# A change to a kernel

A Trainium2 kernel in raw Bass for eight cores. Each change is traced through the code before it is run; then its result is given, and at the end why.

## The inputs

From the reference program:

~~~python
kernel_name = 'mk_hybrid_d1_jaxref_r8_91c56b'
~~~

The reference program's inputs, by name, type and shape, before any split over the cores:

~~~text
L0_attn_a_x: float32 [16, 256, 128]
L0_attn_a_W_attn: float32 [128, 384]
L0_attn_a_W_proj: float32 [128, 128]
L0_attn_b_W_in: float32 [128, 512]
L0_attn_b_conv_w: float32 [4, 1, 256]
L0_attn_b_conv_b: float32 [256]
L0_attn_b_W_x: float32 [256, 96]
L0_attn_b_W_dt: float32 [64, 256]
L0_attn_b_b_dt: float32 [256]
L0_attn_b_A_log: float32 [256, 16]
L0_attn_b_D: float32 [256]
L0_attn_b_W_out: float32 [256, 128]
L0_ffn_w_freq_real: float32 [128, 128]
L0_ffn_w_freq_imag: float32 [128, 128]
L0_ffn_bias: float32 [128]
~~~

## The kernel

This version passes the check below. Parts that the changes do not touch are left out, as marked.

~~~python
from contextlib import ExitStack
import numpy as np
import concourse.bass as bass
from concourse import mybir
F32 = mybir.dt.float32
BF16 = mybir.dt.bfloat16
ALU = mybir.AluOpType
ACT = mybir.ActivationFunctionType
AX = mybir.AxisListType
NCORES = 8
P = 128
B, T, C = 16 // NCORES, 256, 128
TT = T // P
NH, HS, NL = 16, 8, 64
NP = NH // 2
HH = NH // 2
POOLED = T // NL
NITER = 6
ZC = NL + HS
VC = 2 * HS
DI, DT = 256, 2
NS, RK, KC = 16, 64, 4
NQ = 2
NU = NS // NQ
PARTS = 3
NBC = 2 * PARTS * NS
IDLE = {"x": (9, 1), "xn": (8, 9), "K": (1, 0), "N": (2, 1), "Y0": (0, 0), "square": (0,) * 2 * NITER,
# ... lines 28 to 34 stand in the diff
    "PE": """
        x/0 x/1 xn/0 xn/1 landmarks/0 landmarks/1 v/0 K/0 K/1 v/1 N.0/0 N.1/0 N.0/1 N.1/1 NT.0/0 NT.1/0 sums/0 NT.0/1
        NT.1/1 N_values/0 sums/1 w/0 N_values/1 w/1 Y0/0 turn_weights/0 Y0/1 square.0/0 square.0/1 L.0/0 cube.0/0
        cube.0/1 square.1/0 fold_back/0 square.1/1 cube.1/0 cube.1/1 square.2/0 square.2/1 cube.2/0 cube.2/1
        fold_projections/0 square.3/0 square.3/1 cube.3/0 cube.3/1 square.4/0 LT.0/0 square.4/1 L.1/0 cube.4/0 L.0/1
        square.5/0 cube.4/1 LT.1/0 cube.5/0 square.5/1 LT.0/1 L_sums/0 L.1/1 L_values/0 proj/0 cube.5/1 f/0 LT.1/1
# ... lines 41 to 47 stand in the diff
        x/0 rstd0/0 x/1 xn/0 xn/1 landmarks/0 q/0 q/1 v/0 landmarks/1 K_exp/0 K_exp/1 v/1 N.0/0 N.1/0 NT.0/0 N.0/1
        N.1/1 NT.1/0 NT.0/1 NT.1/1 w/0 w/1 turn_weights/0 Yc.0/0 Yc.0/1 Yc.1/0 Yc.1/1 L_sub.0/0 Yc.2/0 Yc.2/1
        fold_back/0 Yc.3/0 Yc.3/1 Yc.4/0 fold_projections/0 Yc.4/1 LT.0/0 L_sub.1/0 Yc.5/0 LT.1/0 L_sub.0/1 Yc.5/1 L_sums/0
        LT.0/1 L_sub.1/1 proj/0 LT.1/1 L_sums/1 stats/0 norm/0 conv/0 res/0 x2T/0 v_gate/0 proj/1 res_gate/0 stats/1 delta/0
# ... lines 52 to 63 stand in the diff
        NT.0/1 sums/0 NT.1/1 w/0 sums/1 w/1 Y0/0 Y0/1 S.0/0 S.0/1 L.0/0 cube.0/0 L_sub.0/0 cube.0/1 S.1/0 S.1/1
        cube.1/0 cube.1/1 S.2/0 S.2/1 cube.2/0 cube.2/1 S.3/0 S.3/1 cube.3/0 cube.3/1 S.4/0 S.4/1 L.1/0 cube.4/0
        L_sub.1/0 L.0/1 S.5/0 L_sub.0/1 cube.4/1 cube.5/0 S.5/1 L_sums/0 L.1/1 L_values/0 L_sub.1/1 proj/0 cube.5/1
        ffn1/0 stats/0 norm/0 L_sums/1 conv/0 L_values/1 proj/1 u/0 ffn1/1 stats/1 sres/0 norm/1
# ... lines 68 to 74 stand in the diff
LN_MOST = 2.0 ** 62
YS = 11.0 / 16.0
Y_IN_S = -3.5 * YS
Y_IN_G = 27.0 / 32.0
SS_IN_Y = -0.25 / YS ** 3
def table_layout(*columns):
    at, tab = 0, {}
    for name, n in columns:
        tab[name] = (at, at + n)
        at += n
    return tab, at
TAB, TABW = table_layout(("ident", P), ("eps", 1), ("one", 1), ("qmask", HH), ("kmask", HH),
                         ("part1", 1), ("part2", 1), ("pick", 2 * NS), ("halfsum", P))
DFT, DFTW = table_layout(("cos", C), ("sin", C), ("nsin", C), ("icos", C), ("insin", C))
def shape_tables():
    tab, dft = np.zeros((P, TABW), np.float32), np.zeros((P, DFTW), np.float32)
    p = np.arange(P)
    def put(name, a):
        tab[:, TAB[name][0]:TAB[name][1]] = a
    def put_dft(name, a):
        dft[:, DFT[name][0]:DFT[name][1]] = a
    put("ident", np.eye(P))
    put("halfsum", (p[:, None] // NL == p[None, :] // NL) / YS)
    in_half = p[:, None] // HS % HH == np.arange(HH)[None, :]
# ... lines 99 to 106 left out
    put("pick", (r < NBC) & (r // (PARTS * NS) == n // NS) & (r % NS == n % NS))
    angle = 2 * np.pi * (np.outer(p, p) % C) / C
# ... lines 109 to 111 left out
    put_dft("icos", -0.5 * np.cos(angle) / C)
    put_dft("insin", 0.5 * np.sin(angle) / C)
    return tab, dft
def steps_of(engine):
    for word in ORDER[engine].split():
        step, b = word.split("/")
        step, _, n = step.partition(".")
# ... lines 119 to 126 left out
def hybrid_layer_kernel(nc, x, W_attn, W_proj, W_in, conv_w, conv_b, W_x, W_dt, b_dt, A_log, D, W_out,
                        w_re, w_im, bias, tab, dft, out):
    ctx = ExitStack()
    with ctx:
# ... lines 131 to 137 left out
        wqkv = sb("wqkv", [P, 3 * C])
        wproj = sb("wproj", [P, C])
# ... lines 140 to 155 left out
        wout = sb("wout", [P, DT, C])
# ... lines 157 to 159 left out
        ffnM = sb("ffnM", [P, C])
        foldedM = sb("foldedM", [P, 1 + DT, C])
        projM, outM = foldedM[:, 0, :], foldedM[:, 1:1 + DT, :]
        bias_b = sb("bias_b", [P, C])
# ... lines 164 to 169 left out
        SC = DT * NQ * T
# ... lines 171 to 176 left out
        ENT = [a.rearrange("p (q t m) -> p q t m", q=NP, t=TT) for a in part(NP * T)]
        ELT = [a.rearrange("p (t q m) -> p t q m", q=NP, t=TT) for a in part(NP * T)]
# ... lines 179 to 181 left out
        def scan_part():
            return [a.rearrange("p (k d n t) -> p k d n t", k=2, d=DT, n=NQ) for a in part(2 * SC)]
        dA, hst, hc = scan_part(), scan_part(), scan_part()
# ... lines 185 to 189 left out
        xin = sb("xin", [P, B, TT, C])
        xT = each("xT", [P, T])
        a_xn = each("a_xn", [P, TT, C])
# ... lines 193 to 195 left out
        v1 = each("v1", [P, TT, NH, VC])
# ... lines 197 to 208 left out
        x1b, x2, m_xn = (each(n, [P, TT, C]) for n in ("x1b", "x2", "m_xn"))
        x3b, x4 = x1b, m_xn
        x2T = each("x2T", [P, T])
        xpT = each("xpT", [P, KC - 1 + T])
        conv1 = each("conv1", [P, T])
        u, sres = each("u", [P, DT, T]), each("sres", [P, DT, T])
        spe, delta, du = each("spe", [P, DT, T]), each("delta", [P, DT, T]), each("du", [P, DT, T])
        bcf = each("bcf", [NBC, T])
        bch = each("bch", [NBC, T], BF16)
        bcs = each("bcs", [P, T], BF16)
        c_sb = each("c_sb", [P, 2, NQ, T])
        ym = each("ym", [P, DT, T])
        st0, mv0 = sb("st0", [P, B * TT, 6]), sb("mv0", [P, B * TT, 2])
        chains, rs0 = sb("chains", [P, 4 * B * TT, 9]), sb("rs0", [P, B * TT, 4])
        newton0 = chains[:, 0:B * TT, :]
        st = [None] + [each(f"st{n}", [P, TT, 6]) for n in (1, 2, 3)]
        mv = [None] + [each(f"mv{n}", [P, TT, 2]) for n in (1, 2, 3)]
        newton = [None] + [[chains[:, (B * n + b) * TT:(B * n + b + 1) * TT, :] for b in range(B)] for n in (1, 2, 3)]
        rs = [None] + [each(f"rs{n}", [P, TT, 4]) for n in (1, 2, 3)]
        PS = ctx.enter_context(nc.psum_tensor("PS", [P, 8, 512], F32))
        def banks(b, first, n=1):
            return PS[:, 4 * b + first:4 * b + first + n, :]
        def bank(b, k):
            return PS[:, 4 * b + k, :]
        def pairs(b):
            return banks(b, 2, 2).rearrange("p e (q m) -> p (e q) m", m=P)
        def first_column(j):
            return NL if j == NITER - 1 else 0
        def sem(name):
            return ctx.enter_context(nc.semaphore(name))
        once = """xT_ps xT_ready a_xn_ready a_xT_ps a_xT_ready xpool_ready lm_ps qz_ready klu_ready kz_ready
            k_ps k_ready q_ps q_ready v_ps v_ready K_ps K_sub K_exp K_ready cs_ps den_ready nv_ps w_ready Y0_ps
# ... lines 241 to 247 stand in the diff
        often = """N_ps N_max N_exp NT_ps NT_out NT_out_v Y_ready Yc_ready sq_ps S_ready G_ready cube_ps L_ps L_max L_sub L_exp
            LT_ps LT_out c_ps b_ps c_ready dA_ready dBu_ready h_ready hc_ready last_hc sum_ps""".split()
        E = {n: [sem(f"{n}{b}") for b in range(B)] for n in often}
        setup = """x_in tab_in qkv_in ffn_in mamba_in x_out newton_ready zeros_ready wconv_ready idle_ready
            turned_ps turned_sb folds_ps M_sb projM_ps projM_sb dt_sb""".split()
        I = {n: sem(n) for n in setup}
        NFFN, NMAMBA = 6, 9
        dve_link, act_link = Link(sem("dve_link")), Link(sem("act_link"))
        heads_go = sem("heads_go")
        block = ctx.enter_context(nc.Block())
        @block.sync
        def _(sp):
            sp.dma_start(xin[:, :, :, :], x.rearrange("b (t p) c -> p b t c", p=P)).then_inc(I["x_in"], 16)
            sp.dma_start(tb[:, :], tab).then_inc(I["tab_in"], 16)
            sp.dma_start(wqkv[:, :], W_attn).then_inc(I["qkv_in"], 16)
            for dst, src in ((df[:, :], dft), (wre[:, :], w_re), (wim[:, :], w_im), (wproj[:, :], W_proj),
                             (wout[:, :, :], W_out.rearrange("(t p) c -> p t c", p=P)),
                             (bias_b[:, :], bias.rearrange("(a c) -> a c", a=1).broadcast_to([P, C]))):
                sp.dma_start(dst, src).then_inc(I["ffn_in"], 16)
            for dst, src in ((wx[:, :, :], W_x.rearrange("(t p) r -> p t r", p=P)), (wdt[:, :], W_dt),
                             (win[:, :], W_in),
                             (convw_b[:, :, :], conv_w[:, :, 0:P].rearrange("k a d -> a k d").broadcast_to([P, KC, P])),
                             (negA[:, :, :], A_log.rearrange("(t p) n -> p t n", p=P))):
                sp.dma_start(dst, src).then_inc(I["mamba_in"], 16)
            sp.dma_start(taps[:, :], conv_w[:, :, P:DI].rearrange("k a p -> p (k a)"),
                         allow_slow_non_contiguous=True).then_inc(I["mamba_in"], 16)
            for dst, src in ((convb, conv_b), (bdt, b_dt), (dskip, D)):
                sp.dma_start(dst[:, :], src.rearrange("(t p) -> p t", p=P),
                             allow_slow_non_contiguous=True).then_inc(I["mamba_in"], 16)
            for b in range(B):
                sp.wait_ge(S["x4_ready"], b + 1)
# ... lines 279 to 281 left out
        def _(pe):
            def turn(dst, src, done):
                for t in range(TT):
                    mm = pe.transpose(dst[:, t * P:(t + 1) * P], src[:, t, :], ident)
                mm.then_inc(done, 1)
            def project(dst, *terms):
                for t in range(TT):
                    for n, (xT, w) in enumerate(terms):
                        mm = pe.matmul(dst[:, t * C:(t + 1) * C], xT[:, t * P:(t + 1) * P], w,
                                       start=(n == 0), stop=(n == len(terms) - 1))
                return mm
# ... lines 293 to 297 left out
            def turn_xn(b, _):
# ... lines 299 to 301 left out
                for k in range(2):
                    for t in range(TT):
                        mm = pe.transpose(bank(b, k)[:, t * P:(t + 1) * P], a_xn[b][:, t, :], ident)
                mm.then_inc(S["a_xT_ps"], 1)
            def landmarks(b):
# ... lines 307 to 309 left out
                for n in range(2):
                    mm = pe.matmul(bank(b, 2 + n)[:, 0:NL], wqkv[:, n * C:(n + 1) * C], xpool[b][:, :],
                                   start=True, stop=True)
                mm.then_inc(S["lm_ps"], 1)
            def k_rows(b):
                pe.wait_ge(S["a_xT_ready"], b + 1)
                pe.matmul(bank(b, 0)[:, 0:T], wqkv[:, C:2 * C], a_xT[b][:, :], start=True, stop=True
                          ).then_inc(S["k_ps"], 1)
            def q_rows(b):
                pe.matmul(bank(b, 1)[:, 0:T], wqkv[:, 0:C], a_xT[b][:, :], start=True, stop=True
                          ).then_inc(S["q_ps"], 1)
            def v_rows(b, _):
                pe.wait_ge(S["k_ready"], b + 1)
                project(bank(b, 0), (a_xT[b], wqkv[:, 2 * C:3 * C])).then_inc(S["v_ps"], 1)
            def half(s):
                return slice(s * NL, (s + 1) * NL)
# ... lines 326 to 349 left out
            def turn_N(b, j):
                pe.wait_ge(E["N_exp"][b], j + 1)
                for s in range(2):
                    for i in range(2):
                        for t in range(TT):
# ... lines 355 to 362 left out
            def N_values(b, _):
                pe.wait_ge(E["NT_out"][b], 2)
                pe.wait_ge(E["NT_out_v"][b], 2)
                for g in range(2):
                    for t in range(TT):
                        for c in range(4):
                            q = 4 * g + c
                            mm = pe.matmul(bank(b, 1)[32 * c:32 * c + 32, g * P:(g + 1) * P],
                                           v1[b][:, t, 2 * q:2 * q + 2, :], ENT[b][:, q, t, :],
                                           start=(t == 0), stop=(t == TT - 1))
# ... lines 373 to 378 left out
            def by_head(b, lhs, rhs, c0, done):
# ... lines 380 to 382 left out
                for s, q in order:
                    h = slice(s * NL, (s + 1) * NL)
                    mm = pe.matmul(pairs(b)[h, q, c0:ZC], lhs[b][h, q, 0:NL], rhs[b][h, q, c0:ZC],
                                   start=True, stop=True)
                mm.then_inc(done, 1)
# ... lines 388 to 399 left out
            def L_scores(b, t):
# ... lines 401 to 407 left out
                else:
                    pe.wait_ge(E["LT_out"][b], t)
                pe.sem_inc(heads_go, 1)
                for s in range(2):
                    h = slice(s * NL, (s + 1) * NL)
                    mm = pe.matmul(bank(b, s), qkT[b][h, 0, t * P:(t + 1) * P], kz[b][h, :, :], start=True, stop=True)
                mm.then_inc(E["L_ps"][b], 1)
            def turn_L(b, t):
# ... lines 416 to 418 left out
                mm.then_inc(E["LT_ps"][b], 1)
# ... lines 420 to 425 left out
            def L_sums(b, _):
                pe.wait_ge(E["LT_out"][b], TT)
# ... lines 428 to 432 left out
            def project_y(b, _):
# ... lines 434 to 436 left out
                for t in range(TT):
                    pe.matmul(bank(b, 2)[:, t * C:(t + 1) * C], xT[b][:, t * P:(t + 1) * P], ident,
                              start=(t == 0), stop=False)
                pe.wait_ge(S["yT_ready"], b + 1)
                for t in range(TT):
                    mm = pe.matmul(bank(b, 2)[:, t * C:(t + 1) * C], yT[b][:, t * P:(t + 1) * P], wproj[:, :],
                                   start=False, stop=(t == TT - 1))
                mm.then_inc(S["proj_ps"], 1)
            def first_ffn(b, _):
                pe.wait_ge(S["yT_ready"], b + 1)
                project(bank(b, 3), (xT[b], ffnM[:, :]), (yT[b], projM)).then_inc(S["f_ps"], 1)
# ... lines 448 to 471 left out
                pe.wait_ge(S["x2_ready"], b + 1)
                turn(bank(b, 1), x2[b], S["x2T_ps"])
            def delta_rows(b, _):
                pe.wait_ge(S["conv1_ready"], b + 1)
                keep_busy(bank(b, 0), IDLE["delta"][b])
                pe.wait_ge(S["u_ready"], b + 1)
                for e in range(DT):
                    for d in range(DT):
                        mm = pe.matmul(bank(b, 0)[:, e * T:(e + 1) * T], wxdt[:, d, e * P:(e + 1) * P], u[b][:, d, :],
                                       start=(d == 0), stop=(d == DT - 1))
                mm.then_inc(S["dt_ps"], 1)
            def bc_rows(b, _):
                pe.wait_ge(S["u_ready"], b + 1)
                pe.wait_ge(S["x2T_ready"], b + 1)
                for d in range(DT):
                    mm = pe.matmul(bank(b, 1)[0:NBC, 0:T], wbc[:, d, :, :, :], u[b][:, d, :],
                                   start=(d == 0), stop=(d == DT - 1))
                mm.then_inc(S["bc_ps"], 1)
            def pick(b, k, s):
                for n in range(NQ):
                    mm = pe.matmul(bank(b, 1)[:, n * T:(n + 1) * T], pick_s[:, s, NQ * k + n, :], bcs[b][:, :],
                                   start=True, stop=True)
                return mm
            def pick_b(b, k):
# ... lines 496 to 535 stand in the diff
                pe.wait_ge(I["mamba_in"], 16 * NMAMBA)
                pe.wait_ge(S["den_ready"], SPARE + 1)
                pe.wait_ge(S["w_ready"], SPARE + 1)
                pe.transpose(bank(SPARE, 1)[:, 0:P], wproj[:, :], ident)
                for d in range(DT):
                    pe.transpose(bank(SPARE, 1)[:, (1 + d) * P:(2 + d) * P], wout[:, d, :], ident)
                for d in range(DT):
                    pe.transpose(bank(SPARE, 0)[0:RK, (2 + d) * P:(3 + d) * P], wx[:, d, 0:RK], ident)
                re, im = bank(SPARE, 0)[:, 0:P], bank(SPARE, 0)[:, P:2 * P]
                pe.matmul(re, wre[:, :], wave("cos"), start=True, stop=False)
                pe.matmul(re, wim[:, :], wave("sin"), start=False, stop=True)
                pe.matmul(im, wim[:, :], wave("cos"), start=True, stop=False)
                pe.matmul(im, wre[:, :], wave("nsin"), start=False, stop=True).then_inc(I["turned_ps"], 1)
            def fold_back(b, _):
                pe.wait_ge(I["turned_sb"], 1)
                pe.matmul(bank(SPARE, 0)[:, 0:P], fT[:, 0, :], wave("icos"), start=True, stop=False)
                pe.matmul(bank(SPARE, 0)[:, 0:P], fT[:, 1, :], wave("insin"), start=False, stop=True
                          ).then_inc(I["folds_ps"], 1)
                for d in range(DT):
                    mm = pe.matmul(bank(SPARE, 1)[:, d * DI:(d + 1) * DI], wxT[:, d, :], wdt[:, :],
                                   start=True, stop=True)
                mm.then_inc(I["folds_ps"], 1)
            def fold_projections(b, _):
                pe.wait_ge(I["M_sb"], 1)
                pe.matmul(bank(SPARE, 0)[:, 0:P], wprojT, ffnM[:, :], start=True, stop=True)
                for d in range(DT):
                    mm = pe.matmul(bank(SPARE, 0)[:, (1 + d) * P:(2 + d) * P], woutT[:, d, :], ffnM[:, :],
# ... lines 563 to 572 left out
            steps = {"x": turn_x, "xn": turn_xn, "landmarks": landmarks_k_q, "K": K_scores, "v": v_rows, "N": N_scores,
                     "NT": turn_N, "sums": column_sums, "N_values": N_values, "w": turn_w, "Y0": first_Y, "square": square, "cube":
                     cube, "L": L_scores, "LT": turn_L, "L_sums": L_sums, "L_values": L_values, "proj": project_y, "f":
                     first_ffn, "norm": turn_m, "conv": conv, "res": residual, "x2T": turn_x2, "delta": delta_rows, "bc":
                     bc_rows, "b": pick_b, "c": pick_c, "sum": sum_states, "out": project_out, "g": second_ffn,
# ... lines 578 to 581 left out
        def _(act):
# ... lines 583 to 585 left out
            def first_rstd(n, b, r, var):
# ... lines 587 to 590 left out
                act.activation(r[:, :, 2:5], r[:, :, 8:9].broadcast_to([P, r.shape[1], 3]), ACT.Exp, scale=-0.5
# ... lines 592 to 631 left out
            def NT_out(b, j):
                act.wait_ge(E["NT_ps"][b], j + 1)
                copy(ENT[b][:, 2 * j:2 * j + 2, :, :], bank(b, 2 * j).rearrange("p (i t m) -> p i t m", i=2, t=TT)
# ... lines 635 to 639 left out
            def L_exp(b, t):
                act.wait_ge(E["L_sub"][b], t + 1)
                if t > 0:
                    act.wait_ge(E["LT_ps"][b], t)
                act.activation(EL[b], EL[b], ACT.Exp).then_inc(E["L_exp"][b], 1)
            def LT_out(b, t):
                act.wait_ge(E["LT_ps"][b], t + 1)
                copy(ELT[b][:, t, :, :].rearrange("p (e q) m -> p e (q m)", e=2), banks(b, 0, 2)
                     ).then_inc(E["LT_out"][b], 1)
# ... lines 649 to 658 left out
            def x2T_out(b, _):
                act.wait_ge(S["x2T_ps"], b + 1)
                copy(x2T[b][:, :], bank(b, 1)[:, 0:T]).then_inc(S["x2T_ready"], 1)
            def gate(g, cut, done, b):
                act.wait_ge(S[cut], b + 1)
                act_link(act, act.activation(g[b][:, :, :], g[b][:, :, :], ACT.Ln, bias=const("one")))
                act.activation(g[b][:, :, :], g[b][:, :, :], ACT.Exp, scale=-1.0).then_inc(S[done], 1)
# ... lines 666 to 687 left out
            def bc_out(b, _):
                act.wait_ge(S["bc_ps"], b + 1)
                copy(bch[b][:, :], bank(b, 1)[0:NBC, 0:T]).then_inc(S["bc_hi"], 1)
            def decay(b, k):
                if k == 0:
                    act.wait_ge(S["delta_ready"], b + 1)
                if k >= 2:
                    act.wait_ge(E["h_ready"][b], k - 1)
                for d in range(DT):
                    for n in range(NQ):
                        ins = act.activation(dA[b][:, k % 2, d, n, 1:T], delta[b][:, d, 1:T], ACT.Exp,
                                             scale=negA[:, d, NQ * k + n:NQ * k + n + 1])
                ins.then_inc(E["dA_ready"][b], 1)
            def c_out(b, k):
                act.wait_ge(E["c_ps"][b], k + 1)
                if k >= 2:
                    act.wait_ge(E["hc_ready"][b], k - 1)
                copy(c_sb[b][:, k % 2, :, :], bank(b, 1).rearrange("p (n t) -> p n t", t=T)
                     ).then_inc(E["c_ready"][b], 1)
# ... lines 707 to 718 left out
            def folded_out(b, _):
                act.wait_ge(I["folds_ps"], 1)
                copy(ffnM[:, :], bank(SPARE, 0)[:, 0:P]).then_inc(I["M_sb"], 1)
# ... lines 722 to 731 left out
            steps = {"x": x_out_of_psum, "rstd0": rstd_0, "xn": a_xT_out, "landmarks": landmarks_k, "q": q_out, "v":
                     v_out, "K_exp": K_exp, "N": N_exp, "NT": NT_out, "Yc": Y_in_G, "L_sub": L_exp, "LT":
                     LT_out, "L_sums": L_sums, "w": wT_out, "proj": rstd_1, "stats": rstd_2, "norm": m_xT_out, "conv": v_exp, "v_gate":
                     v_gate, "res": res_exp, "x2T": x2T_out, "res_gate": res_gate, "delta": sp_exp, "bc": bc_out, "soft":
# ... lines 736 to 740 left out
        def _(pool):
# ... lines 742 to 756 left out
            def spread(ap, n):
                return ap.unsqueeze(2).broadcast_to([ap.shape[0], ap.shape[1], n])
            def pickers(b, _):
                for s in range(2):
                    pool.tensor_copy(pick_s[:, s, :, :], spread(const("pick")[:, s * NS:(s + 1) * NS], P))
            def mamba_weights(b, _):
                pool.wait_ge(I["mamba_in"], 16 * NMAMBA)
                pool.tensor_tensor(wconv[:, :, :], convw_b[:, :, :],
                                   win[:, 0:P].unsqueeze(1).broadcast_to([P, KC, P]), ALU.mult)
                for d in range(DT):
                    for s in range(2):
                        pool.tensor_copy(wbc[:, d, s, :, :], wx[:, d, RK + s * NS:RK + (s + 1) * NS].unsqueeze(1)
                                         .broadcast_to([P, PARTS, NS]))
                pool.tensor_tensor(ddiag[:, :, :], ident.unsqueeze(1).broadcast_to([P, DT, P]),
                                   spread(dskip[:, :], P), ALU.mult).then_inc(I["wconv_ready"], 1)
            def landmark_keys(b, _):
                pool.wait_ge(S["klu_ready"], b + 1)
                pool.tensor_tensor(kz[b][:, :, :], klu[b][:, :].unsqueeze(1).broadcast_to([P, HH, NL]),
                                   spread(const("kmask"), NL), ALU.mult).then_inc(S["kz_ready"], 1)
            def Y_less_S(b, j):
                pool.wait_ge(E["Yc_ready"][b], j + 1)
                pool.wait_ge(E["S_ready"][b], j + 1)
                c0 = first_column(j)
                pool.tensor_tensor(Gz[b][:, :, c0:ZC], Gz[b][:, :, c0:ZC], Sz[b][:, :, c0:ZC], ALU.subtract
                                   ).then_inc(E["G_ready"][b], 1)
            def first_decay(b, _):
                pool.wait_ge(S["x2_ready"], b + 1)
                pool.memset(dA[b][:, :, :, :, 0:1].rearrange("p k d n t -> p (k d n t)"), 0.0
                            ).then_inc(S["dA_zero"], 1)
            def cut(b, g, ready, done):
                pool.wait_ge(S[ready], b + 1)
                pool.tensor_scalar(g[b][:, :, :], g[b][:, :, :], LN_MOST, None, ALU.min).then_inc(S[done], 1)
            def cut_v(b, _):
                cut(b, vgate, "ve_ready", "ve_cut")
            def cut_res(b, _):
# ... lines 792 to 797 stand in the diff
                if k >= 2:
                    pool.wait_ge(E["sum_ps"][b], k - 1)
                pool.tensor_tensor(hc[b][:, k % 2].rearrange("p d n t -> p d (n t)"),
                                   hst[b][:, k % 2].rearrange("p d n t -> p d (n t)"),
                                   c_sb[b][:, k % 2].rearrange("p n t -> p (n t)").unsqueeze(1)
# ... lines 803 to 809 stand in the diff
        def _(dve):
            def spread(ap, n):
                return ap.unsqueeze(2).broadcast_to([ap.shape[0], ap.shape[1], n])
            def statistics(tiles, s, m, done):
                for t, rows in enumerate(tiles):
                    ins = dve.bn_stats(s[:, t, :], rows)
                dve_link(dve, ins)
                for t in range(len(tiles)):
                    ins = dve.bn_aggr(m[:, t, :], s[:, t, :])
                ins.then_inc(done, 1)
            def refine(n, b, r, c, var):
                if n == 0:
                    dve.wait_ge(I["newton_ready"], 2)
                dve.wait_ge(var_ready[n], b + 1)
                ins = dve.tensor_scalar(c[:, :, 1], var, EPS, None, ALU.add)
                dve.wait_ge(rs_ready[n], b + 1)
                dve_link(dve, ins)
                for t in range(c.shape[1]):
                    ins = dve.tensor_tensor_scan(r[:, t, :], c[:, t, 0:4], c[:, t, 4:8], 0.0, ALU.mult, ALU.add)
                dve_link(dve, ins)
            def stats_of(n, b, src):
                statistics([src[b][:, t, :] for t in range(TT)], st[n][b], mv[n][b], var_ready[n])
            def normalise(dst, src, m, r, t0, done):
                for t in range(TT):
                    ins = dve.tensor_scalar(dst[:, t, :], src[:, t, :], m[:, t0 + t, 0:1], r[:, t0 + t, 3:4],
                                            ALU.subtract, ALU.mult)
                ins.then_inc(done, 1)
            def pool_rows(b, _):
                dve.wait_ge(S["a_xT_ps"], b + 1)
                dve.tensor_reduce(xpool[b][:, :], bank(b, 1)[:, 0:T].rearrange("p (l r) -> p l r", r=POOLED),
                                  AX.X, ALU.add).then_inc(S["xpool_ready"], 1)
            def landmark_queries(b, _):
                dve.wait_ge(S["lm_ps"], b + 1)
                dve.tensor_tensor(qz[b][:, :, :], bank(b, 2)[:, 0:NL].unsqueeze(1).broadcast_to([P, HH, NL]),
                                  spread(const("qmask"), NL), ALU.mult).then_inc(S["qz_ready"], 1)
            def K_less_max(b, _):
# ... lines 846 to 849 left out
                dve.tensor_tensor(Kw[b][:, :, 0:NL].rearrange("p (s i) m -> p s i m", s=2), sc,
                                  mx.unsqueeze(3).broadcast_to([P, 2, 4, NL]), ALU.add).then_inc(S["K_sub"], 1)
# ... lines 852 to 856 left out
            def NT_out(b, j):
                dve.wait_ge(E["NT_ps"][b], j + 1)
                dve.tensor_copy(ENT[b][:, 4 + 2 * j:6 + 2 * j, :, :],
                                bank(b, 2 * j + 1).rearrange("p (i t m) -> p i t m", i=2, t=TT)
                                ).then_inc(E["NT_out_v"][b], 1)
            def K_softmax(b, _):
                dve.wait_ge(S["K_exp"], b + 1)
                dve_link(dve, dve.tensor_reduce(sumK[b][:, :], Kw[b][:, :, 0:NL], AX.X, ALU.add))
                dve_link(dve, dve.reciprocal(rsumK[b][:, :], sumK[b][:, :]))
                dve.tensor_tensor(Kw[b][:, :, 0:NL], Kw[b][:, :, 0:NL], spread(rsumK[b][:, :], NL), ALU.mult
# ... lines 867 to 872 left out
            def N_rows(b, _):
                dve.wait_ge(S["nv_ps"], b + 1)
                nv = bank(b, 1)[:, T:T + NP * 2 * VC].rearrange("p (q c) -> p q c", c=2 * VC)
                for s in range(2):
                    h = slice(s * NL, (s + 1) * NL)
                    ins = dve.reciprocal(rsumN[b][h, :], nv[h, :, s * VC + HS])
                dve_link(dve, ins)
                for s in range(2):
                    h = slice(s * NL, (s + 1) * NL)
                    ins = dve.tensor_tensor(Kw[b][h, :, NL:ZC], nv[h, :, s * VC:s * VC + HS],
                                            spread(rsumN[b][h, :], HS), ALU.mult)
                ins.then_inc(S["w_ready"], 1)
            def first_Y(b, _):
                dve.wait_ge(S["Y0_ps"], b + 1)
                dve.tensor_tensor(Yz[b][:, :, :], pairs(b)[:, :, 0:ZC], spread(rden[b][:, :], ZC), ALU.mult
                                  ).then_inc(E["Y_ready"][b], 1)
            def S_of_square(b, j):
                dve.wait_ge(E["sq_ps"][b], j + 1)
                dve.scalar_tensor_tensor(out=Sz[b][:, :, :], in0=Yz[b][:, :, :], scalar=Y_IN_S,
                                         in1=pairs(b)[:, :, 0:ZC], op0=ALU.mult, op1=ALU.add
                                         ).then_inc(E["S_ready"][b], 1)
            def next_Y(b, j):
                dve.wait_ge(E["cube_ps"][b], j + 1)
                dve.wait_ge(E["G_ready"][b], j + 1)
                if j < NITER - 1:
                    dve.scalar_tensor_tensor(out=Yz[b][:, :, :], in0=pairs(b)[:, :, 0:ZC], scalar=SS_IN_Y,
                                             in1=Gz[b][:, :, :], op0=ALU.mult, op1=ALU.add
                                             ).then_inc(E["Y_ready"][b], 1)
                else:
                    for s in range(2):
                        h = slice(s * NL, (s + 1) * NL)
                        ins = dve.scalar_tensor_tensor(out=zp[b][h, :, 0, s * HS:(s + 1) * HS],
                                                       in0=pairs(b)[h, :, NL:ZC], scalar=SS_IN_Y,
                                                       in1=Gz[b][h, :, NL:ZC], op0=ALU.mult, op1=ALU.add)
# ... lines 907 to 912 left out
            def L_less_max(b, t):
                dve.wait_ge(E["L_max"][b], t + 1)
                if t > 0:
                    dve.wait_ge(E["LT_ps"][b], t)
                dve.tensor_tensor(EL[b], L_flat(b), spread(nmaxL[b][:, :], NL), ALU.add).then_inc(E["L_sub"][b], 1)
            def L_rows(b, _):
                dve.wait_ge(S["rsumL_ready"], b + 1)
                dve_link(dve, dve.tensor_tensor(errL[b][:, :], bank(b, 0)[:, 0:T], rsumL[b][:, :], ALU.mult))
                dve_link(dve, dve.scalar_tensor_tensor(out=errL[b][:, :], in0=errL[b][:, :], scalar=2.0,
                                                       in1=rsumL[b][:, :], op0=ALU.subtract, op1=ALU.mult))
            def attended(b, _):
                dve.wait_ge(S["y_ps"], b + 1)
                dve.scalar_tensor_tensor(out=yT[b][:, :], in0=bank(b, 1)[:, 0:T], scalar=-1.0, in1=errL[b][:, :],
                                         op0=ALU.mult, op1=ALU.mult).then_inc(S["yT_ready"], 1)
            def rows_of(b, k):
                return bank(b, k)[:, 0:T].rearrange("p (t c) -> p t c", c=C)
            def add_bias(n, b, dst, k):
                statistics([rows_of(b, k)[:, t, :] for t in range(TT)], st[n][b], mv[n][b], var_ready[n])
                dve.wait_ge(I["ffn_in"], 16 * NFFN)
                dve_link(dve, dve.tensor_tensor(dst[b][:, :, :], rows_of(b, k),
                                                bias_b[:, :].unsqueeze(1).broadcast_to([P, TT, C]), ALU.add))
            def ffn(n, b, dst, src, k, ps, done):
                refine(n, b, rs[n][b], newton[n][b], mv[n][b][:, :, 1])
                dve.wait_ge(S[ps], b + 1)
                for t in range(TT):
                    ins = dve.scalar_tensor_tensor(out=dst[b][:, t, :], in0=bank(b, k)[:, t * C:(t + 1) * C],
                                                   scalar=rs[n][b][:, t, 3:4], in1=src[b][:, t, :],
                                                   op0=ALU.mult, op1=ALU.add)
                ins.then_inc(S[done], 1)
# ... lines 942 to 952 left out
            def convolve(b, _):
                dve.wait_ge(I["mamba_in"], 16 * NMAMBA)
                dve.wait_ge(S["v1_ps"], b + 1)
                dve_link(dve, dve.tensor_scalar(conv1[b][:, :], bank(b, 0)[:, 0:T], taps[:, 0:1], convb[:, 1:2],
                                                ALU.mult, ALU.add))
                for k in range(1, KC):
                    ins = dve.scalar_tensor_tensor(out=conv1[b][:, :], in0=bank(b, 0)[:, k:k + T],
                                                   scalar=taps[:, k:k + 1], in1=conv1[b][:, :],
                                                   op0=ALU.mult, op1=ALU.add)
# ... lines 962 to 964 left out
            def silu_v(b, _):
                dve.wait_ge(S["vgate_ready"], b + 1)
                dve.scalar_tensor_tensor(out=u[b][:, 0, :], in0=bank(b, 2)[:, 0:T], scalar=convb[:, 0:1],
                                         in1=vgate[b][:, 0, :], op0=ALU.add, op1=ALU.mult)
                dve.tensor_tensor(u[b][:, 1, :], conv1[b][:, :], vgate[b][:, 1, :], ALU.mult).then_inc(S["u_ready"], 1)
            def silu_res(b, _):
                dve.wait_ge(S["rgate_ready"], b + 1)
                dve.tensor_tensor(sres[b][:, :, :], bank(b, 3).rearrange("p (d t) -> p d t", t=T), rgate[b][:, :, :],
                                  ALU.mult).then_inc(S["sres_ready"], 1)
            def split_bc(b, _):
                dve.wait_ge(S["bc_hi"], b + 1)
                dve_link(dve, dve.scalar_tensor_tensor(out=bcf[b][:, :], in0=bch[b][:, :],
                                                       scalar=const("part1")[0:NBC, :], in1=bank(b, 1)[0:NBC, 0:T],
                                                       op0=ALU.mult, op1=ALU.add))
                dve_link(dve, dve.tensor_copy(bch[b][:, :], bcf[b][:, :]))
                dve.scalar_tensor_tensor(out=bcs[b][0:NBC, :], in0=bch[b][:, :], scalar=const("part2")[0:NBC, :],
                                         in1=bcf[b][:, :], op0=ALU.mult, op1=ALU.add).then_inc(S["bc_ready"], 1)
            def softplus(b, _):
                dve.wait_ge(S["sp_ready"], b + 1)
                for d in range(DT):
                    ins = dve.scalar_tensor_tensor(out=delta[b][:, d, :], in0=bank(b, 0)[:, d * T:(d + 1) * T],
                                                   scalar=bdt[:, d:d + 1], in1=spe[b][:, d, :],
                                                   op0=ALU.add, op1=ALU.max)
                ins.then_inc(S["delta_ready"], 1)
                dve.wait_ge(S["delta_ready"], b + 1)
                dve_link(dve, dve.tensor_tensor(du[b][:, :, :], delta[b][:, :, :], u[b][:, :, :], ALU.mult))
            def driven(b):
                return banks(b, 2, 2).rearrange("p d (n t) -> p d n t", t=T)
            def drive(b, k):
                dve.wait_ge(E["b_ps"][b], k + 1)
                if k == 0:
                    dve.wait_ge(S["sres_ready"], b + 1)
                else:
                    dve.wait_ge(E["h_ready"][b], k)
                dve.tensor_tensor(driven(b), bank(b, 1).rearrange("p (n t) -> p n t", t=T).unsqueeze(1)
                                  .broadcast_to([P, DT, NQ, T]),
                                  du[b][:, :, :].unsqueeze(2).broadcast_to([P, DT, NQ, T]), ALU.mult
                                  ).then_inc(E["dBu_ready"][b], 1)
            def scan(b, k):
                dve.wait_ge(E["dBu_ready"][b], k + 1)
                dve.wait_ge(E["dA_ready"][b], k + 1)
                if k == 0:
                    dve.wait_ge(S["dA_zero"], b + 1)
                if k >= 2:
# ... lines 1009 to 1027 stand in the diff
            def second_ffn_stats(b, _):
                dve.wait_ge(S["out_ps"], b + 1)
                add_bias(3, b, x3b, 1)
            def second_ffn(b, _):
                ffn(3, b, x4, x3b, 2, "g_ps", "x4_ready")
            def first_norm(b, _):
                normalise(a_xn[b], xin[:, b], mv0, rs0, b * TT, S["a_xn_ready"])
            dve.memset(idle[:, :], 0.0).then_inc(I["idle_ready"], 1)
            dve.wait_ge(I["x_in"], 16)
            statistics([xin[:, b, t, :] for b in range(B) for t in range(TT)], st0, mv0, var_ready[0])
            refine(0, 0, rs0, newton0, mv0[:, :, 1])
            dve.wait_ge(I["tab_in"], 16)
            steps = {"xn": first_norm, "pool": pool_rows, "landmarks": landmark_queries, "K": K_less_max, "N": N_max,
                     "K_sum": K_softmax, "NT": NT_out, "sums": denominators, "w": N_rows, "Y0": first_Y, "S": S_of_square,
                     "cube": next_Y, "L": L_max, "L_sub": L_less_max, "L_sums": L_rows, "L_values": attended, "proj": first_ffn_stats, "ffn1": first_ffn, "stats": mamba_stats, "norm": mamba_norm,
                     "conv": convolve, "u": silu_v, "sres": silu_res, "bc": split_bc, "soft": softplus, "drive": drive, "scan": scan, "hc": last_times_c,
                     "gated": gated, "out": second_ffn_stats, "ffn2": second_ffn}
            for step, b, n in steps_of("DVE"):
                steps[step](b, n)
_INS = ['L0_attn_a_x', 'L0_attn_a_W_attn', 'L0_attn_a_W_proj', 'L0_attn_b_W_in', 'L0_attn_b_conv_w',
        'L0_attn_b_conv_b', 'L0_attn_b_W_x', 'L0_attn_b_W_dt', 'L0_attn_b_b_dt', 'L0_attn_b_A_log',
        'L0_attn_b_D', 'L0_attn_b_W_out', 'L0_ffn_w_freq_real', 'L0_ffn_w_freq_imag', 'L0_ffn_bias']
def kernel(**inputs):
    import numpy as _np
    import concourse.bacc as _bacc
    from concourse import mybir as _mybir
    from concourse.bass_utils import run_bass_kernel_spmd as _run
    nc = _bacc.Bacc("TRN2", target_bir_lowering=False, num_devices=NCORES)
# ... lines 1056 to 1059 left out
    for name, a in arrays.items():
        shards = _np.split(a, NCORES) if name == "L0_attn_a_x" else [a] * NCORES
# ... lines 1062 to 1064 left out
    args.append(nc.dram_tensor("out_x", (B, T, C), F32, kind="ExternalOutput").ap())
# ... lines 1066 to 1068 left out
~~~

## The check

Each version is built for the chip and then run in the instruction-level simulator with its race detector on. The run must end, and the outputs must be finite and agree with the reference within bounds. A version can fail by a data race, a semaphore race, a deadlock, NaN or inf, wrong values, a read of memory that it has not written, or a refusal by the build. The simulator fills memory that was never written with NaN and refuses most reads of bytes that still belong to an earlier tile.

## Change 1, to the kernel above

~~~diff
--- before.py
+++ after.py
@@ -28,7 +28,7 @@
         "cube": (0,) * 2 * NITER, "proj": (0, 0), "norm": (0, 0), "conv": (0, 0),
         "delta": (0, 0), "b": (0, 0)}
 SPARE = B - 1
-POOL_UNITS = (range(NU), range(NU - 1))
+SUMMED = (NU, NU - 1)
 WIDE = 7
 EPS = 1e-5
 ORDER = {
@@ -41,7 +41,7 @@
         L_sums/1 L_values/1 norm/0 conv/0 res/0 x2T/0 proj/1 f/1 delta/0 norm/1 bc/0 conv/1 res/1 x2T/1 b.0/0 c.0/0
         b.1/0 delta/1 bc/1 c.1/0 b.0/1 sum.0/0 b.2/0 c.0/1 b.1/1 sum.1/0 c.1/1 c.2/0 sum.0/1 b.3/0 b.2/1 c.2/1 sum.1/1
         c.3/0 b.3/1 sum.2/0 b.4/0 c.3/1 sum.2/1 c.4/0 sum.3/0 b.4/1 b.5/0 c.5/0 c.4/1 sum.4/0 b.5/1 b.6/0 sum.3/1
-        c.5/1 sum.4/1 c.6/0 sum.5/0 b.6/1 b.7/0 c.6/1 c.7/0 sum.5/1 b.7/1 sum.6/0 c.7/1 sum.6/1 sum.7/0 sum.7/1 out/0
+        c.5/1 sum.4/1 c.6/0 sum.5/0 b.6/1 b.7/0 c.6/1 c.7/0 sum.5/1  sum.6/0 c.7/1 b.7/1 sum.6/1 sum.7/0 out/0
         out/1 g/0 g/1
     """,
     "ACT": """
@@ -52,12 +52,12 @@
         soft/0 bc/0 norm/1 decay.0/0 conv/1 res/1 x2T/1 v_gate/1 decay.1/0 c.0/0 res_gate/1 delta/1 bc/1 soft/1
         decay.2/0 decay.0/1 c.1/0 decay.1/1 c.0/1 decay.2/1 decay.3/0 c.1/1 c.2/0 decay.3/1 decay.4/0 c.2/1 c.3/0
         decay.4/1 decay.5/0 c.3/1 decay.5/1 c.4/0 c.4/1 decay.6/0 c.5/0 decay.7/0 decay.6/1 c.5/1 c.6/0 decay.7/1
-        c.6/1 c.7/0 out/0 out/1
+        c.6/1 c.7/1 c.7/0 out/0 out/1
     """,
     "POOL": """
         landmarks/0 landmarks/1 G.0/0 G.0/1 G.1/0 G.1/1 G.2/0 G.2/1 G.3/0 G.3/1 G.4/0 pickers/0 G.4/1 mamba_weights/0
         G.5/0 G.5/1 ffn1/0 cut_v/0 cut_res/0 delta/0 ffn1/1 cut_v/1 cut_res/1 delta/1 scan.0/0 scan.1/0 scan.0/1 scan.1/1 scan.2/0 scan.2/1 scan.3/0
-        scan.3/1 scan.4/0 scan.4/1 scan.5/0 scan.5/1 scan.6/0 scan.6/1 scan.7/0
+        scan.3/1 scan.4/0 scan.4/1 scan.5/0 scan.5/1 scan.6/0 gc.7/1 scan.6/1 scan.7/0
     """,
     "DVE": """
         xn/0 xn/1 pool/0 pool/1 landmarks/0 landmarks/1 K/0 K/1 K_sum/0 N.0/0 N.1/0 N.0/1 N.1/1 K_sum/1 NT.0/0 NT.1/0
@@ -68,7 +68,7 @@
         soft/0 conv/1 bc/0 drive.0/0 u/1 scan.0/0 drive.1/0 sres/1 scan.1/0 bc/1
         soft/1 drive.0/1 scan.0/1 drive.2/0 drive.1/1 scan.1/1 scan.2/0 drive.2/1 drive.3/0 scan.2/1 scan.3/0
         drive.3/1 drive.4/0 scan.3/1 scan.4/0 drive.4/1 drive.5/0 scan.4/1 scan.5/0 drive.5/1 drive.6/0 scan.5/1
-        scan.6/0 drive.6/1 drive.7/0 scan.6/1 scan.7/0 drive.7/1 scan.7/1 hc.7/1 gated/0 gated/1 out/0 out/1 ffn2/0
+        scan.6/0 drive.6/1 drive.7/0 scan.6/1 scan.7/0 drive.7/1 scan.7/1 gated/1 hc.7/1 gated/0 out/0 out/1 ffn2/0
         ffn2/1
     """,
 }
@@ -241,7 +241,7 @@
             wT_ps wT_ready zp_ready Ls_ps rsumL_ready y_ps yT_ready proj_ps f_ps x2_ready
             m_xn_ready m_xT_ps m_xT_ready x2T_ps x2T_ready v1_ps conv1_ready conv_ps ve_ready ve_cut vgate_ready u_ready
             res_ps re_ready re_cut rgate_ready sres_ready dt_ps spe_ready spe_cut sp_ready delta_ready
-            bc_ps bc_hi bc_ready dA_zero ym_ready out_ps g_ps x4_ready""".split()
+            bc_ps bc_hi bc_ready dA_zero c_gated ym_ready out_ps g_ps x4_ready""".split()
         S = {n: sem(n) for n in once}
         var_ready = [sem(f"var_ready{n}") for n in range(4)]
         rs_ready = [sem(f"rs_ready{n}") for n in range(4)]
@@ -496,40 +496,54 @@
                 if k == 0:
                     keep_busy(bank(b, 2), IDLE["b"][b])
                     pe.wait_ge(S["bc_ready"], b + 1)
+                elif k < SUMMED[b]:
+                    pe.wait_ge(E["c_ready"][b], k)
+                else:
+                    pe.wait_ge(E["c_ready"][b], k + 1)
+                pick(b, k, 0).then_inc(E["b_ps"][b], 1)
+            def pick_c(b, k):
+                if k < SUMMED[b]:
+                    pe.wait_ge(E["dBu_ready"][b], k + 1)
                 else:
                     pe.wait_ge(E["c_ready"][b], k)
-                pick(b, k, 0).then_inc(E["b_ps"][b], 1)
-            def pick_c(b, k):
-                pe.wait_ge(E["dBu_ready"][b], k + 1)
                 pick(b, k, 1).then_inc(E["c_ps"][b], 1)
             def sum_states(b, k):
-                if k in POOL_UNITS[b]:
-                    pe.wait_ge(E["hc_ready"][b], k + 1)
-                else:
-                    pe.wait_ge(E["last_hc"][b], k + 1 - len(POOL_UNITS[b]))
+                pe.wait_ge(E["hc_ready"][b], k + 1)
                 for n in range(NQ):
                     mm = pe.matmul(bank(b, 0), ident, hc[b][:, k % 2, :, n, :], start=(k == 0 and n == 0),
-                                   stop=(k == NU - 1 and n == NQ - 1))
+                                   stop=(k == SUMMED[b] - 1 and n == NQ - 1))
                 if k == 0:
                     for d in range(DT):
                         mm = pe.matmul(bank(b, 0)[:, d * T:(d + 1) * T], ddiag[:, d, :], u[b][:, d, :],
                                        start=False, stop=False)
                 mm.then_inc(E["sum_ps"][b], 1)
+            def gated_rows(b):
+                rows = [(0, d, ym[b][:, d, :]) for d in range(DT)]
+                for k in range(SUMMED[b], NU):
+                    rows += [(NQ * d + n + 1, d, hc[b][:, k % 2, d, n, :]) for d in range(DT) for n in range(NQ)]
+                return rows
             def project_out(b, _):
+                pe.wait_ge(E["dBu_ready"][b], NU)
                 for t in range(TT):
                     pe.matmul(bank(b, 1)[:, t * C:(t + 1) * C], x2T[b][:, t * P:(t + 1) * P], ident,
                               start=(t == 0), stop=False)
                 pe.wait_ge(S["ym_ready"], b + 1)
-                for d in range(DT):
+                rows = gated_rows(b)
+                for i, (done, d, row) in enumerate(rows):
+                    if done:
+                        pe.wait_ge(E["last_hc"][b], done)
                     for t in range(TT):
-                        mm = pe.matmul(bank(b, 1)[:, t * C:(t + 1) * C], ym[b][:, d, t * P:(t + 1) * P], wout[:, d, :],
-                                       start=False, stop=(d == DT - 1 and t == TT - 1))
+                        mm = pe.matmul(bank(b, 1)[:, t * C:(t + 1) * C], row[:, t * P:(t + 1) * P], wout[:, d, :],
+                                       start=False, stop=(i == len(rows) - 1 and t == TT - 1))
                 mm.then_inc(S["out_ps"], 1)
             def second_ffn(b, _):
                 pe.wait_ge(S["x2T_ready"], b + 1)
                 pe.wait_ge(S["ym_ready"], b + 1)
-                rows = [ym[b][:, d, :] for d in range(DT)]
-                project(bank(b, 2), (x2T[b], ffnM[:, :]), *((rows[d], outM[:, d, :]) for d in range(DT))
+                pe.wait_ge(E["h_ready"][b], 2 * NU - SUMMED[b])
+                rows = gated_rows(b)
+                if rows[-1][0]:
+                    pe.wait_ge(E["last_hc"][b], rows[-1][0])
+                project(bank(b, 2), (x2T[b], ffnM[:, :]), *((row, outM[:, d, :]) for _, d, row in rows)
                         ).then_inc(S["g_ps"], 1)
             def turn_weights(b, _):
                 pe.wait_ge(I["ffn_in"], 16 * NFFN)
@@ -792,6 +806,13 @@
                 cut(b, rgate, "re_ready", "re_cut")
             def cut_delta(b, _):
                 cut(b, spe, "spe_ready", "spe_cut")
+            def c_gated(b, k):
+                pool.wait_ge(E["c_ready"][b], k + 1)
+                pool.wait_ge(E["sum_ps"][b], k - 1)
+                pool.wait_ge(S["sres_ready"], b + 1)
+                pool.tensor_tensor(hc[b][:, k % 2], c_sb[b][:, k % 2].unsqueeze(1).broadcast_to([P, DT, NQ, T]),
+                                   sres[b][:, :, :].unsqueeze(2).broadcast_to([P, DT, NQ, T]), ALU.mult
+                                   ).then_inc(S["c_gated"], 1)
             def times_c(b, k):
                 pool.wait_ge(E["h_ready"][b], k + 1)
                 pool.wait_ge(E["c_ready"][b], k + 1)
@@ -803,7 +824,7 @@
                                    .broadcast_to([P, DT, NQ * T]), ALU.mult).then_inc(E["hc_ready"][b], 1)
             pool.wait_ge(I["tab_in"], 16)
             steps = {"pickers": pickers, "mamba_weights": mamba_weights, "landmarks": landmark_keys, "G": Y_less_S, "ffn1":
-                     first_decay, "cut_v": cut_v, "cut_res": cut_res, "delta": cut_delta, "scan": times_c}
+                     first_decay, "cut_v": cut_v, "cut_res": cut_res, "delta": cut_delta, "scan": times_c, "gc": c_gated}
             for step, b, n in steps_of("POOL"):
                 steps[step](b, n)
         @block.vector
@@ -1009,19 +1030,25 @@
                     dve.wait_ge(E["hc_ready"][b], k - 1)
                 def flat(a):
                     return a.rearrange("p d n t -> p (d n t)")
+                if k >= SUMMED[b]:
+                    for d in range(DT):
+                        h = slice(d, d + 1)
+                        dve.tensor_tensor_scan(flat(hst[b][:, k % 2, h]), flat(dA[b][:, k % 2, h]),
+                                               flat(driven(b)[:, h]), 0.0, ALU.mult, ALU.add
+                                               ).then_inc(E["h_ready"][b], 1)
+                    return
                 dve.tensor_tensor_scan(flat(hst[b][:, k % 2]), flat(dA[b][:, k % 2]), flat(driven(b)), 0.0,
                                        ALU.mult, ALU.add
                                        ).then_inc(E["h_ready"][b], 1)
             def last_times_c(b, k):
-                dve.wait_ge(E["h_ready"][b], k + 1)
-                dve.wait_ge(E["c_ps"][b], k + 1)
-                dve.wait_ge(E["sum_ps"][b], k - 1)
-                dve.tensor_tensor(hc[b][:, k % 2].rearrange("p d n t -> p d (n t)"),
-                                  hst[b][:, k % 2].rearrange("p d n t -> p d (n t)"),
-                                  bank(b, 1).unsqueeze(1).broadcast_to([P, DT, NQ * T]), ALU.mult
-                                  ).then_inc(E["last_hc"][b], 1)
+                dve.wait_ge(S["c_gated"], 1)
+                for d in range(DT):
+                    dve.wait_ge(E["h_ready"][b], k + 1 + d)
+                    for n in range(NQ):
+                        dve.tensor_tensor(hc[b][:, k % 2, d, n, :], hst[b][:, k % 2, d, n, :], hc[b][:, k % 2, d, n, :],
+                                          ALU.mult).then_inc(E["last_hc"][b], 1)
             def gated(b, _):
-                dve.wait_ge(E["sum_ps"][b], NU)
+                dve.wait_ge(E["sum_ps"][b], SUMMED[b])
                 dve.wait_ge(S["sres_ready"], b + 1)
                 dve.tensor_tensor(ym[b][:, :, :], bank(b, 0).rearrange("p (d t) -> p d t", t=T), sres[b][:, :, :],
                                   ALU.mult).then_inc(S["ym_ready"], 1)
~~~

### Trace

1. The diff, in order:
 - `POOL_UNITS` becomes `SUMMED = (NU, NU - 1)`, that is (8, 7).
 - PE order: `c.7/1` moves before `b.7/1`, and `sum.7/1` goes.
 - ACT order gains `c.7/1` before `c.7/0`. POOL order gains `gc.7/1`.
 - DVE order: the tail `hc.7/1 gated/0 gated/1` becomes `gated/1 hc.7/1 gated/0`.
 - New semaphore `c_gated`.
 - PE: waits in `pick_b`, `pick_c` and `sum_states`; new `gated_rows`; `project_out` (bank 1) and `second_ffn` (bank 2) take up to six rows.
 - POOL: `c_gated` writes `hc[b][:, k % 2]`.
 - DVE: the scan of unit 7 of batch 1 is split by `d`; `last_times_c` becomes four in-place products; `gated` waits for `SUMMED[b]`.

2. Bank (1,1) under the new pick order. `pick_c(1,7)` takes the else branch and waits `c_ready[1] >= 7`, which means ACT's `c_out(1,6)` has read the bank. Is the drive's read of unit 6 finished too? `pick_c(1,6)` had already waited `dBu_ready[1] >= 7`. Then `pick_b(1,7)` waits `c_ready[1] >= 8`, the read by `c_out(1,7)`. Next, `drive(1,7)` waits `b_ps >= 8`. Each overwrite of this bank follows its reader.

3. `c_sb` and `hc`, slot 1 of batch 1. `c_out(1,7)` waits `hc_ready[1] >= 6`, so POOL has finished unit 5, the last reader of that `c_sb` slot. `c_gated(1,7)` waits `c_ready[1] >= 8`, `sum_ps[1] >= 6` and `sres_ready >= 2`. The sixth sum is unit 5, the last reader of `hc` slot 1. Unit 6 uses slot 0. No overlap. The broadcast operands have shape [128,2,2,256] and all lie in SBUF, as GpSimd needs.

4. Can the new orders form a cycle? POOL's `gc.7/1` needs PE's `sum.5/1` and `c.7/1`. PE reaches `c.7/1` after `sum.6/0`, which needs `hc_ready[0] >= 7` from POOL's `scan.6/0`, placed before `gc.7/1`. ACT's `c.7/1` needs PE's `c.7/1`, whose wait is met by ACT's earlier `c.6/1`. PE's `b.7/1` needs that ACT copy. POOL's `scan.6/1` then feeds PE's `sum.6/1`; `scan.7/0` needs ACT's `c.7/0`, whose PE pick stands earlier. DVE's `scan.6/1` precedes `drive.7/1`. No cycle here.

5. Split scan. For batch 1, units 0 to 6 bring `h_ready[1]` to 7, and the two halves bring it to 8 and 9. `last_times_c` waits `k + 1 + d`, i.e. 8 and 9. `second_ffn` waits `2 * NU - SUMMED[b]`: 16-7=9 for batch 1 and 16-8=8 for batch 0. Both are the final counts. Does splitting change the recurrence? `dA` column 0 is zeroed for every d and n by `first_decay`, so each row restarts and an initial 0.0 gives the same values.

6. Four products. `last_hc[1]` goes 1,2,3,4, and `gated_rows` uses `NQ * d + n + 1` = 1,2,3,4 for the same (d,n). The product is hst·(c·sres), and the projection sums these rows with `ym`, which holds the gated sum of units 0 to 6. Algebraically this equals the former gating of all eight. `sum_states(1,6)` now carries stop, and `gated(1)` waits `sum_ps[1] >= 7`, its final count.

7. Bank (b,1) at `project_out`. For batch 1, `dBu_ready[1] >= 8` covers the drive read of `b.7/1`. For batch 0 the last tenant is `c.7/0`, read by ACT. Is that read ordered? PE has passed `sum.7/0`, which waited `hc_ready[0] >= 8`; POOL's `times_c(0,7)` had waited `c_ready[0] >= 8`. Closed through that chain. Bank (b,2) in `second_ffn` is covered by the final `h_ready`, since the scans are its last readers.

8. `ym_ready` and the swapped gates. The name stands in `once`, and `S = {n: sem(n) for n in once}` makes one semaphore for both batches. `gated` ends with `.then_inc(S["ym_ready"], 1)`. `project_out` does `pe.wait_ge(S["ym_ready"], b + 1)`. With the former order, value 1 meant `ym[0]` and value 2 meant `ym[1]`. Now DVE runs `gated/1` first, so value 1 means only `ym[1]`; value 2 comes after `hc.7/1` and `gated/0`.
 PE runs `out/0` first: b=0, wait for value 1, then `ym[b][:, d, :]` with b=0, the rows of `ym[0]`. The only write of `ym[0]` visible here is `gated/0`, which comes later.

9. Does anything else order `gated/0` before that read? PE's preceding step is `sum.7/0`, and `gated/0` waits `sum_ps[0] >= 8`, which that step gives. That orders the sum before the gate, not the gate before `out/0`. The wait on `dBu_ready[0] >= 8` is met by `drive.7/0`, well before the gates. For batch 0, `gated_rows` has only rows with `done` 0, so no `last_hc` wait intervenes. The read at PE and the write at DVE are unordered.
 On the probable schedule PE is released by `gated/1`, while DVE still has four products of `hc.7/1` to do before `gated/0`. PE then reads the first 128 columns of `ym[0]` before they exist. No earlier tenant of `ym[0]` is printed, since it is its own `each("ym", ...)` buffer, so the bytes may be NaN fill.

10. The rest of the tail. `out/1` waits for 2, which implies both gates, so its `ym[1]` read is safe. `g/0` comes after `out/1` on PE's stream, so the value is already 2 when it reads `ym[0]`. Only `out/0` is exposed. The semaphore's increments both come from DVE in program order, so the wait for 1 is always met by the same increment. It is a wrong meaning of the count, and not two increments racing to meet one wait.

11. Weighing. The picks, the slot reuse, the split scan and the counts close. The shared `ym_ready` does not: `out/0` is released by batch 1's gate and reads `ym[0]` with no order against `gated/0`. This holds on every schedule where DVE follows its list. The race detector should report PE's read of `ym[0]` against DVE's write. The same fault could instead surface as NaN or as an unwritten read, depending on which test speaks first. The unordered pair is the root, so a data race is the forecast.

Verdict before the run: it fails with a data race (chance of passing: 4 in 100).

### Result

The version read memory that it had not written, or went out of bounds.

~~~text
RuntimeError: Attempt to read data for sbuf tensor ym_0 (id: 115) accessed memory that's uninitialized
~~~

## Trying a fix

Steps 8 and 9 found it: the unwritten `ym_0` is `ym[0]`, read by `out/0` after a count that `gated/1` supplied. The waits need counts in the new gate order, `B - b`; `second_ffn` has the same slip, masked by PE order, and is mended too.

~~~diff
--- before.py
+++ after.py
@@ -528,5 +528,5 @@
                     pe.matmul(bank(b, 1)[:, t * C:(t + 1) * C], x2T[b][:, t * P:(t + 1) * P], ident,
                               start=(t == 0), stop=False)
-                pe.wait_ge(S["ym_ready"], b + 1)
+                pe.wait_ge(S["ym_ready"], B - b)
                 rows = gated_rows(b)
                 for i, (done, d, row) in enumerate(rows):
@@ -539,5 +539,5 @@
             def second_ffn(b, _):
                 pe.wait_ge(S["x2T_ready"], b + 1)
-                pe.wait_ge(S["ym_ready"], b + 1)
+                pe.wait_ge(S["ym_ready"], B - b)
                 pe.wait_ge(E["h_ready"][b], 2 * NU - SUMMED[b])
                 rows = gated_rows(b)
~~~

Batch 0 now waits for 2, which `gated/0` supplies, and batch 1 for 1, from `gated/1`; both increments are ordered on DVE. Holding `out/0` longer makes no cycle, since `sum.7/0` and `sum.6/1` precede it on PE and `hc.7/1` needs no later PE step. No semaphore is added. The remaining risk is a hidden fault in the tail or the rounding of the separate rows. Chance of passing: 88 in 100.

The patched version passed the check.

The run confirms the two new counts together; the `second_ffn` hunk was not tested alone, and the patched version was not run on a chip. It cures the fault: `out/0` now waits for both gates, `out/1` for its own. No part of the change is given up, but the counts are tied to the order `gated/1`, `gated/0`. By the code, putting `gated/0` back in front of `gated/1`, with the waits left at `b + 1`, would also serve, at the cost of that reordering; this was not run.

## Why change 1 failed

A wait on a shared running count proves only that so many increments have come. Below the total, it names a batch only through the order in which the producer's list makes them. Before the change DVE ran `gated/0 gated/1`, so `b + 1` in `project_out` and `second_ffn` fitted that order. This follows from the code.

A chip would be harmed as well: the Trainium skill's overview says that engines run in parallel and synchronize only through semaphores, so PE could multiply stale SBUF bytes into `out/0`.

The trace in hindsight. Steps 8 and 9 found the cause, but step 11 chose the wrong class. It called the unordered pair "the root" and forecast a data race. Step 9 had already set down what pointed to the other class: four products stand between the two gates, and `ym[0]` has no printed earlier writer. The check gives no order between its tests, so the report itself could not be derived, but these facts deserved more weight than "may be NaN fill".

Step 10 is right that `out/1` and `g/0` are safe. The patched version leaves the picks, the slot reuse, the split scan and the four products as the change wrote them, and it passed, which agrees with steps 2 to 7.

To carry over. When a change reorders the producers on one engine, check every wait on a semaphore that both batches share as a running count against the new order. If the early reader's buffer has no earlier writer, give the unwritten read more weight than the race in the forecast.
